# Rework of the tail of the second layer: gather windows, late-row slots with a zero-row default, and the order of the final output stores

A Trainium2 kernel in raw Bass, reviewed for correctness before it was run.

## The reference

~~~python
import numpy as np
import jax
import jax.numpy as jnp
def _softmax(x, axis=-1):
    return jax.nn.softmax(x, axis=axis)
def _gelu(x):
    return jax.nn.gelu(x, approximate=True)
def _silu(x):
    return jax.nn.silu(x)
def _sigmoid(x):
    return jax.nn.sigmoid(x)
def _layernorm(x, axis=-1, eps=1e-05):
    m = jnp.mean(x, axis=axis, keepdims=True)
    v = jnp.var(x, axis=axis, keepdims=True)
    return (x - m) / jnp.sqrt(v + eps)
def _scatter_add(tgt, idx, src, axis=0):
    return tgt.at[idx].add(src)
def _segment_sum(src, seg, n):
    return jax.ops.segment_sum(src, seg, n)
kernel_name = 'mk_adj_preln_d2_adj_r2_24ec30'
def setup_inputs(seed: int=0):
    np.random.seed(seed)
    _w = jnp.asarray
    def _rec_inputs():
        import jax
        import jax.numpy as jnp
        _gk = jax.random.key(seed)
        x = -0.000929 + 1 * jax.random.normal(jax.random.fold_in(_gk, 1), (8192, 64), jnp.float32)
        _w = (1.0 + jnp.arange(8192, dtype=jnp.float32)) ** (-0.5)
        _w = _w / _w.mean()
        _pij = jnp.clip(0.000244141 * _w[:, None] * _w[None, :], 0.0, 1.0)
        _a = jax.random.uniform(jax.random.fold_in(_gk, 2), (8192, 8192)) < _pij
        _a = jnp.logical_or(_a, jnp.eye(8192, dtype=bool))
        _af = _a.astype(jnp.float32)
        _af = _af * jax.random.uniform(jax.random.fold_in(_gk, 3), (8192, 8192), jnp.float32, 0.05, 1)
        adj = _af
        return (x, adj)
    x, adj = _rec_inputs()
    def _L0_gnn_setup():
        import jax, jax.numpy as jnp
        import numpy as np
        N, D, H = (8192, 64, 128)
        GAIN = 0.2
        key = jax.random.key(seed)
        ks = jax.random.split(key, 6)
        X = jax.random.normal(ks[0], (N, D), dtype=jnp.float32)
        t = jax.random.uniform(ks[1], (1,), dtype=jnp.float32)
        Wt = jax.random.uniform(ks[2], (N, N), dtype=jnp.float32)
        B = GAIN * jnp.eye(D, dtype=jnp.float32) + 0.01 * jax.random.normal(ks[3], (D, D), dtype=jnp.float32)
        W1 = jax.random.normal(ks[4], (D + 1, H), dtype=jnp.float32) * (1.0 / np.sqrt(D + 1))
        b1 = jnp.zeros((H,), dtype=jnp.float32)
        W2 = jax.random.normal(ks[5], (H, D), dtype=jnp.float32) * (1.0 / np.sqrt(H))
        b2 = jnp.zeros((D,), dtype=jnp.float32)
        return {'X': X, 't': t, 'Wt': Wt, 'B': B, 'W1': W1, 'b1': b1, 'W2': W2, 'b2': b2}
    _L0_gnn_all = _L0_gnn_setup()
    _L0_gnn_in = {k: v for k, v in _L0_gnn_all.items() if k in ('t', 'B', 'W1', 'b1', 'W2', 'b2')}
    del _L0_gnn_all
    def _L1_gnn_setup():
        import jax, jax.numpy as jnp
        import numpy as np
        N = 2048
        F = 64
        H = 8
        D = 8
        key = jax.random.key(seed)
        k1, k2, k3, k4, k5, k6 = jax.random.split(key, 6)
        X = jax.random.normal(k1, (N, F), dtype=jnp.float32)
        A = (jax.random.uniform(k2, (N, N)) < 0.01).astype(jnp.float32)
        A = jnp.maximum(A, jnp.eye(N, dtype=jnp.float32))
        lim_w = np.sqrt(6.0 / (F + H * D)).astype(np.float32)
        W = jax.random.uniform(k3, (F, H * D), minval=-lim_w, maxval=lim_w, dtype=jnp.float32)
        lim_a = np.sqrt(6.0 / (1 + H * D)).astype(np.float32)
        att_self = jax.random.uniform(k4, (H, D), minval=-lim_a, maxval=lim_a, dtype=jnp.float32)
        att_neigh = jax.random.uniform(k5, (H, D), minval=-lim_a, maxval=lim_a, dtype=jnp.float32)
        bias = jnp.zeros((H, D), dtype=jnp.float32)
        return {'X': X, 'A': A, 'W': W, 'att_self': att_self, 'att_neigh': att_neigh, 'bias': bias}
    _L1_gnn_all = _L1_gnn_setup()
    _L1_gnn_in = {k: v for k, v in _L1_gnn_all.items() if k in ('W', 'att_self', 'att_neigh', 'bias')}
    del _L1_gnn_all
    return {'x': x, 'adj': adj, 'L0_gnn_t': _L0_gnn_in['t'], 'L0_gnn_B': _L0_gnn_in['B'], 'L0_gnn_W1': _L0_gnn_in['W1'], 'L0_gnn_b1': _L0_gnn_in['b1'], 'L0_gnn_W2': _L0_gnn_in['W2'], 'L0_gnn_b2': _L0_gnn_in['b2'], 'L1_gnn_W': _L1_gnn_in['W'], 'L1_gnn_att_self': _L1_gnn_in['att_self'], 'L1_gnn_att_neigh': _L1_gnn_in['att_neigh'], 'L1_gnn_bias': _L1_gnn_in['bias']}
def reference(x, adj, L0_gnn_t, L0_gnn_B, L0_gnn_W1, L0_gnn_b1, L0_gnn_W2, L0_gnn_b2, L1_gnn_W, L1_gnn_att_self, L1_gnn_att_neigh, L1_gnn_bias):
    import jax
    import jax.numpy as jnp
    def _L0_gnn_ref(X, t, Wt, B, W1, b1, W2, b2):
        import jax, jax.numpy as jnp
        import numpy as np
        N, D, H = (8192, 64, 128)
        GAIN = 0.2
        n = X.shape[0]
        tcol = jnp.broadcast_to(t.reshape(1, 1), (n, 1))
        h = jnp.tanh(jnp.concatenate([X, tcol], axis=1) @ W1 + b1)
        u_intra = h @ W2 + b2
        XB = X @ B.T
        u_comm = Wt @ XB - jnp.sum(Wt, axis=1, keepdims=True) * XB
        return u_intra + u_comm
    def _L1_gnn_ref(X, A, W, att_self, att_neigh, bias):
        import jax, jax.numpy as jnp
        import numpy as np
        N = 2048
        F = 64
        H = 8
        D = 8
        feats = (X @ W).reshape(-1, H, D)
        a_self = jnp.einsum('nhd,hd->nh', feats, att_self)
        a_neigh = jnp.einsum('nhd,hd->nh', feats, att_neigh)
        scores = a_self.T[:, :, None] + a_neigh.T[:, None, :]
        scores = jax.nn.leaky_relu(scores, negative_slope=0.2)
        scores = scores + (-10000000000.0 * (1.0 - A))[None, :, :]
        attn = jax.nn.softmax(scores, axis=-1)
        out = jnp.einsum('hij,jhd->ihd', attn, feats)
        out = out + bias[None, :, :]
        out = out.reshape(-1, H * D)
        return jax.nn.relu(out)
    h = jnp.maximum(_layernorm(x, axis=-1), 0.0)
    x = x + _L0_gnn_ref(h, L0_gnn_t, adj, L0_gnn_B, L0_gnn_W1, L0_gnn_b1, L0_gnn_W2, L0_gnn_b2)
    h = jnp.maximum(_layernorm(x, axis=-1), 0.0)
    x = x + _L1_gnn_ref(h, adj, L1_gnn_W, L1_gnn_att_self, L1_gnn_att_neigh, L1_gnn_bias)
    return x
_drawn_inputs = setup_inputs
def setup_inputs(seed=0):
    import zlib
    import numpy as np
    out = dict(_drawn_inputs(seed))
    spreads = {'L0_gnn_b1': (0.0, 0.1), 'L0_gnn_b2': (0.0, 0.1), 'L1_gnn_bias': (0.0, 0.1)}
    factors = {}
    for name, (base, spread) in spreads.items():
        noise = np.random.default_rng([zlib.crc32(name.encode()), seed]).standard_normal(out[name].shape)
        drawn = base * np.exp(spread * noise) if base else spread * noise
        out[name] = jnp.asarray(drawn.astype(out[name].dtype))
    for name, factor in factors.items():
        out[name] = (out[name] * factor).astype(out[name].dtype)
    return out
~~~

## The kernel before

This version passed the check below.

Parts that the change does not touch are left out, as marked.

~~~python
from contextlib import ExitStack
import concourse.bass as bass
from concourse import mybir
F32 = mybir.dt.float32
F16 = mybir.dt.float16
I32 = mybir.dt.int32
U32 = mybir.dt.uint32
ALU = mybir.AluOpType
ACT = mybir.ActivationFunctionType
AX = mybir.AxisListType
P = 128
N = 8192
D = 64
HID = 128
HEADS, HD = 8, 8
NB = N // P
W = 512
S = N // W
TB = W // P
CB = 8
NC = NB // CB
RING = 4
HALF = CB * W // 2
PAIRED = (0, 1, 2, 5, 6, 7)
NPAIR = len(PAIRED)
PBUF = 2
CLS = 2
ROUND = 2.0 ** -10
FLOOR = 2.0 ** -14
QUAD = 32
FA = D + 2 * HEADS
EPS = 1e-5
SLOPE = 0.2
MASK = 1e10
LEAD = 505.0
HALF_SCORE = 50.0
SLOTS = 8
SPAN = 8192
WINDOWS = ((11, 0, 12), (12, 12, 28), (13, 28, 46), (14, 46, 48), (15, 48, 60))
EARLY = WINDOWS[-1][1]
SURE = 14
KEPT = SURE * TB
LATE = 15 * TB
def build(nc, x, adj, adj_t, w1, w1_t, b1, t_in, w2, b2, b_t, w_gat, w_gat_t, att_self, att_neigh, bias, out):
    with ExitStack() as ctx:
        def sb(name, shape, dt=F32):
            return ctx.enter_context(nc.sbuf_tensor(name, shape, dt))
        def pb(name, shape, dt=F32):
            return ctx.enter_context(nc.psum_tensor(name, shape, dt))
        def sem(name):
            return ctx.enter_context(nc.semaphore(name))
        raw_dram = nc.dram_tensor("raw_dram", (P, NB * D), F32, kind="Internal").ap()
        agg_dram = nc.dram_tensor("agg_dram", (N + P, D), F32, kind="Internal").ap()
        neigh_dram = nc.dram_tensor("neigh_dram", (HEADS, N), F32, kind="Internal").ap()
        ring = sb("ring", [P, RING * CB * W])
        gathered = sb("gathered", [P, NB, D])
        ones_cols = sb("ones_cols", [P, QUAD])
        h_t = sb("h_t", [P, N // 2])
        x_pb = sb("x_pb", [P, NB, D])
        x_tq = sb("x_tq", [P, NB, D])
        scores = sb("scores", [P, NB * 2 * HEADS])
# ... lines 62 to 99 left out
        top_cls = sb("top_cls", [P, TB, 8])
        idx_cls = sb("idx_cls", [P, TB, 8], U32)
        top_cand = sb("top_cand", [P, TB, 8])
        idx_cand = sb("idx_cand", [P, TB, 8], U32)
        cls_row = sb("cls_row", [P, TB, CLS], U32)
        cls_step = sb("cls_step", [P, TB])
        bound = sb("bound", [P, TB])
# ... lines 107 to 109 left out
        unsure_top = sb("unsure_top", [P, 8])
        unsure_int = sb("unsure_int", [P, 1], U32)
        unsure_s = sb("unsure_s", [P, 1], U32)
        unsure_k = sb("unsure_k", [P, 1], U32)
        unsure_cls = sb("unsure_cls", [P, CLS], U32)
        unsure_at = sb("unsure_at", [P, 1])
        unsure_node = sb("unsure_node", [P, 1])
        unsure_row = sb("unsure_row", [P, CLS], U32)
        unsure_cand = sb("unsure_cand", [P, CLS * NB])
        unsure_lead = sb("unsure_lead", [P, 8])
        unsure_idx = sb("unsure_idx", [P, 8], U32)
        unsure_step = sb("unsure_step", [P, 1])
        unsure_second = sb("unsure_second", [P, 1])
# ... lines 123 to 125 left out
        at_second = sb("at_second", [P, TB])
        in_class = sb("in_class", [P, TB])
        lead = sb("lead", [P, NB, 2])
        third = sb("third", [P, NB])
        best = sb("best", [P, NB], U32)
        gap = sb("gap", [P, 4, NB])
        good = sb("good", [P, 16])
        agg = sb("agg", [P, TB * D])
        agg_pre = sb("agg_pre", [P, TB * D])
        agg_last = sb("agg_last", [P, TB, D])
        is_late = sb("is_late", [P, LATE])
        late_key = sb("late_key", [P, LATE])
        late_span = sb("late_span", [P, LATE], I32)
        late_base = sb("late_base", [P, SLOTS], I32)
        late_none = sb("late_none", [P, SLOTS], I32)
        late_top = sb("late_top", [P, SLOTS])
        late_int = sb("late_int", [P, SLOTS], U32)
        late_s = sb("late_s", [P, SLOTS], U32)
        late_at = sb("late_at", [P, SLOTS])
        late_k = sb("late_k", [P, SLOTS], U32)
        late_from = sb("late_from", [P, SLOTS], U32)
        late_row = sb("late_row", [P, SLOTS], U32)
        late_agg = work[:, 0:SLOTS * D].rearrange("q (k d) -> q k d", d=D)
        flag = sb("flag", [1, 1], I32)
        acc = [pb(f"acc{i}", [P, W]) for i in range(2)]
        row_sums = pb("row_sums", [P, W])
        ps_hid = pb("ps_hid", [P, W])
        ps_acc = pb("ps_acc", [P, TB, 2 * D])
        ps_xb = pb("ps_xb", [P, TB, D])
        ps_turn = pb("ps_turn", [P, W])
        ps_feat = pb("ps_feat", [P, TB, FA])
        consts_in = sem("consts_in")
        att_in = sem("att_in")
        x_b2_done = sem("x_b2_done")
        x_in = [sem(f"x_in{k}") for k in range(2)]
        x_tq_in = sem("x_tq_in")
        pool_const = sem("pool_const")
        dve_const = sem("dve_const")
        w_ext_ready = sem("w_ext_ready")
# ... lines 165 to 224 left out
        best_done = sem("best_done")
        got = [sem(f"got{w}") for w in range(len(WINDOWS) + 1)]
        late_chain = sem("late_chain")
        late_ready = sem("late_ready")
        late_in = sem("late_in")
        late_out = sem("late_out")
# ... lines 231 to 235 left out
        out_done = sem("out_done")
        stored = sem("stored")
        sp_past = sem("sp_past")
        pool_past = sem("pool_past")
# ... lines 240 to 258 left out
        x_by_q = x.rearrange("(s q k) d -> q s (k d)", q=P, k=TB)
        out_by_q = out.rearrange("(s q k) d -> q s (k d)", q=P, k=TB)
        agg_by_q = agg_dram[0:N, :].rearrange("(s q k) d -> q s (k d)", q=P, k=TB)
        classes = adj.rearrange("i (p b) -> (i p) b", b=NB)
# ... lines 263 to 274 left out
        def _(sp):
            def load_x(k, b0, b1_):
                sp.dma_start(x_pb[:, b0:b1_, :], x_by_p[:, b0:b1_, :]).then_inc(x_in[k], 16)
            load_x(0, 0, 2 * CB)
            sp.dma_start(slot(0), adj_t[0]).then_inc(chunk_in[0], 16)
# ... lines 280 to 283 left out
                sp.wait_ge(pe_chunk, s * NC + (c - RING + 1))
                sp.wait_ge(half_done, s * NC + (c - RING + 1))
                sp.sem_inc(sp_past, 1)
                added = added_by(c - RING) if c >= RING else added_by(c + NC - RING) - NPAIR
                sp.wait_ge(pair_done, s * NPAIR + added)
                sp.sem_inc(sp_past, 1)
                src = adj_t[bass.ds(s * NC + c, 1)].rearrange("a p f -> (a p) f")
                sp.dma_start(slot(c), src).then_inc(chunk_in[c % RING], 16)
            def load_first(c):
                sp.wait_ge(pe_chunk, c - RING + 1)
                sp.wait_ge(half_done, c - RING + 1)
                sp.dma_start(slot(c), adj_t[c]).then_inc(chunk_in[c % RING], 16)
            for c in range(RING, NC):
                load_first(c)
            sp.dma_start(x_tq[:, :, :].rearrange("q (s k) d -> q s (k d)", k=TB), x_by_q).then_inc(x_tq_in, 16)
            with sp.Fori(1, S) as s:
                for c in range(NC):
                    load(s, c)
            sp.dma_start(out_by_q[:, S - 1, :], x_pb[:, 0:TB, :].rearrange("q k d -> q (k d)")).then_inc(stored, 16)
            sp.wait_ge(got[len(WINDOWS) - 1], 16 * (LATE - EARLY))
            sp.wait_ge(agg_last_ready, 2)
            sp.dma_start(agg_by_q[:, S - 1, :], agg_last[:, :, :].rearrange("q k d -> q (k d)")).then_inc(agg_last_stored, 16)
            def store(n, t0, t1):
                sp.wait_ge(out_done, n + 1)
                sp.dma_start(out_by_q[:, t0 // TB:t1 // TB, :],
                             gathered[:, t0:t1, :].rearrange("q (s k) d -> q s (k d)", k=TB)).then_inc(stored, 16)
            store(0, 0, EARLY)
            store(1, EARLY, LATE)
            sp.wait_ge(late_out, 16 * SLOTS)
            store(2, LATE, NB)
            sp.wait_ge(stored, 16 * 4)
            sp.wait_ge(raw_stored, 16 * S)
            sp.wait_ge(flag_done, 1)
            general = sp.value_load(flag[0:1, 0:1], min_val=0, max_val=1)
            with sp.If(general != 0):
                sp.wait_ge(gen_copied, NB // 4)
                sp.dma_start(neigh_dram, work[0:HEADS, 0:N]).then_inc(gen_neigh_stored, 16)
                sp.dma_start(gathered[:, :, :].rearrange("q t d -> q (t d)"), raw_dram).then_inc(gen_raw_in, 16)
                sp.wait_ge(gen_neigh_stored, 16)
                adj_rows = adj.rearrange("(s q k) j -> s k q j", q=P, k=TB)
                out_rows = out.rearrange("(s q k) d -> s k q d", q=P, k=TB)
                with sp.Fori(0, S) as s:
                    for k in range(TB):
                        ib = s * TB + k
                        sp.wait_ge(gen_head, s * (TB * HEADS) + (k * HEADS + 1))
                        sp.sem_inc(sp_past, 1)
                        sp.dma_start(ring[:, 0:N], adj_rows[bass.ds(s, 1), k].rearrange("a q j -> (a q) j"))\
                            .then_inc(gen_row_in, 16)
                        with sp.Fori(0, HEADS) as h:
# ... lines 333 to 343 left out
        def _(pool):
            for n, (dst, value) in enumerate(((ones[:, :], 1.0), (eps[:, :], EPS), (ones_cols[:, :], 1.0),
                                              (head_mask[:, :], 1.0), (b_t_diag[:, :], 0.0), (w_ext[:, :], 0.0), (w1_sb[:, :], 0.0),
                                              (ident[:, :], 0.0))):
                pool.memset(dst, value).then_inc(pool_const, 1)
                pool.wait_ge(pool_const, n + 1)
            pool.affine_select(out=ident[:, :], in_=ident[:, :], compare_op=ALU.not_equal, fill=1.0,
                               base=0, pattern=[[-1, P]], channel_multiplier=1).then_inc(pool_const, 1)
            pool.wait_ge(pool_const, 9)
            pool.affine_select(out=head_mask[:, :], in_=head_mask[:, :], compare_op=ALU.is_ge, fill=0.0,
                               base=0, pattern=[[-HD, HEADS]], channel_multiplier=1).then_inc(pool_const, 1)
            pool.wait_ge(pool_const, 10)
            pool.affine_select(out=head_mask[:, :], in_=head_mask[:, :], compare_op=ALU.is_ge, fill=0.0,
                               base=HD - 1, pattern=[[HD, HEADS]], channel_multiplier=-1)\
                .then_inc(pool_const, 1)
            pool.wait_ge(pool_const, 11)
            pool.iota(node[:, :].rearrange("q (s k) -> q s k", k=TB), pattern=[[W, S], [1, TB]], base=0,
                      channel_multiplier=TB)\
                .then_inc(pool_const, 1)
            def load_weights():
                for dst, src in ((w_gat_t_sb[:, :], w_gat_t), (w1_sb[0:D, 0:HID], w1), (w1_sb[D:P, HID:2 * HID], w1), (w2_sb[:, :], w2),
                                 (hid_bias[:, 0:1], b1), (hid_bias[:, 1:2], w1_t),
                                 (hid_bias[:, 2:3], t_in.to_broadcast([HID, 1])),
                                 (b_t_twice[0:D, :], b_t), (b_t_twice[D:P, :], b_t),
                                 (b_t_diag[0:D, 0:D], b_t), (b_t_diag[D:P, D:2 * D], b_t),
                                 (b2_row[:, :], b2.to_broadcast([P, D])),
                                 (w_ext[0:D, 0:D], w_gat), (w_ext[D:P, FA:FA + D], w_gat), (bias_row[:, :], bias.to_broadcast([P, D]))):
                    pool.dma_start(dst, src).then_inc(consts_in, 16)
                pool.dma_start(att_col[:, 0:1], att_self).then_inc(att_in, 16)
                pool.dma_start(att_col[:, 1:2], att_neigh).then_inc(att_in, 16)
            pool.wait_ge(pool_const, 12)
            load_weights()
            pool.memset(agg[:, :], 0.0).then_inc(pool_const, 1)
            pool.iota(late_span[:, :], pattern=[[-SPAN, LATE]], base=(NB - 1) * SPAN, channel_multiplier=0).then_inc(pool_const, 1)
            pool.iota(late_base[:, :], pattern=[[0, SLOTS]], base=(S - 1) * W + TB - 1, channel_multiplier=TB)\
                .then_inc(pool_const, 1)
            pool.iota(late_none[:, :], pattern=[[0, SLOTS // TB], [SPAN, TB]], base=0, channel_multiplier=0).then_inc(pool_const, 1)
            pool.iota(span_t[:, :], pattern=[[-P * P, KEPT]], base=(NB - 1) * P * P, channel_multiplier=0).then_inc(pool_const, 1)
            pool.wait_ge(pool_const, 17)
            for z in range(WINDOWS[0][0], S):
                pool.dma_start(agg_by_q[:, z, :], agg[:, :]).then_inc(zero_stored, 16)
            pool.dma_start(agg_dram[N:N + P, :], agg[:, 0:D]).then_inc(zero_stored, 16)
            pool.wait_ge(consts_in, 16 * 15)
            pool.wait_ge(x_tq_in, 16)
            pool.wait_ge(zero_stored, 16 * (S - WINDOWS[0][0] + 1))
            def add_b2(s):
                x1 = x_tq[:, bass.ds(s * TB, TB), :]
                pool.tensor_tensor(x1, x1, b2_row[:, :].unsqueeze(1).to_broadcast([P, TB, D]),
                                   ALU.add).then_inc(x_b2_done, 1)
            def store_agg(s):
                pool.wait_ge(agg_ready, s + 1)
                pool.dma_start(agg_by_q[:, bass.ds(s, 1), :].rearrange("q a f -> q (a f)"), agg[:, :]).then_inc(agg_stored, 16)
            def fetch_rows(k0, k1, cls=1):
                for k in range(k0, k1):
                    for g in range(cls):
                        pool.indirect_dma_start(
                            out=cand[:, k, g * NB:(g + 1) * NB], out_offset=None, in_=classes,
                            in_offset=bass.IndirectOffsetOnAxis(ap=cls_row[:, k, g:g + 1], axis=0),
                        ).then_inc(cand_in, 16)
            def fetch_candidates(s, k0=0, k1=TB, cls=1):
                pool.wait_ge(cls_row_done, s + 1)
                pool.sem_inc(pool_past, 1)
                fetch_rows(k0, k1, cls)
            def gather(w, t0, t1):
                pool.wait_ge(best_done, (t1 + TB - 1) // TB)
                for t in range(t0, t1):
                    pool.indirect_dma_start(
                        out=gathered[:, t, :], out_offset=None, in_=agg_dram,
                        in_offset=bass.IndirectOffsetOnAxis(ap=best[:, t:t + 1], axis=0),
                    ).then_inc(got[w], 16)
            add_b2(0)
            fetch_candidates(0)
            add_b2(1)
            n0 = WINDOWS[0][0]
            with pool.Fori(1, n0) as s:
                add_b2(s + 1)
                store_agg(s - 1)
                fetch_candidates(s)
            for w, (known, t0, t1) in enumerate(WINDOWS[:-1]):
                cls = 1 if known < SURE else CLS
                add_b2(known + 1)
                fetch_candidates(known, 0, TB // 2, cls)
                if w:
                    pool.wait_ge(got[w - 1], 16 * (WINDOWS[w - 1][2] - WINDOWS[w - 1][1]))
                store_agg(known - 1)
                fetch_rows(TB // 2, TB, cls)
                pool.wait_ge(agg_stored, 16 * known)
                gather(w, t0, t1)
            pool.wait_ge(unsure_row_done, 1)
            for g in range(CLS):
                pool.indirect_dma_start(
                    out=unsure_cand[:, g * NB:(g + 1) * NB], out_offset=None, in_=classes,
                    in_offset=bass.IndirectOffsetOnAxis(ap=unsure_row[:, g:g + 1], axis=0),
                ).then_inc(unsure_in, 16)
            w = len(WINDOWS) - 1
            pool.wait_ge(got[w - 1], 16 * (WINDOWS[w - 1][2] - WINDOWS[w - 1][1]))
            store_agg(S - 2)
            fetch_candidates(S - 1, 0, TB, CLS)
            pool.wait_ge(agg_stored, 16 * (S - 1))
            gather(w, WINDOWS[w][1], WINDOWS[w][2])
            pool.wait_ge(agg_last_stored, 16)
            pool.wait_ge(late_ready, 2)
            for k in range(SLOTS):
                pool.indirect_dma_start(
                    out=late_agg[:, k, :], out_offset=None, in_=agg_dram,
                    in_offset=bass.IndirectOffsetOnAxis(ap=late_from[:, k:k + 1], axis=0),
                ).then_inc(late_in, 16)
            gather(len(WINDOWS), LATE, LATE + 2)
            pool.wait_ge(late_in, 16 * SLOTS)
            pool.wait_ge(stored, 16 * 3)
            def scatter(k):
                pool.indirect_dma_start(
                    out=out, out_offset=bass.IndirectOffsetOnAxis(ap=late_row[:, k:k + 1], axis=0),
                    in_=late_agg[:, k, :], in_offset=None, compute_op=ALU.add,
                ).then_inc(late_out, 16)
            for k in range(TB):
                scatter(k)
            gather(len(WINDOWS), LATE + 2, NB)
            pool.wait_ge(late_out, 16 * TB)
            for k in range(TB, SLOTS):
                scatter(k)
        @block.scalar
        def _(act):
            act.wait_ge(pool_const, 12)
            def square(g):
                act.wait_ge(pro_centred, g + 1)
                if g >= 2:
                    act.wait_ge(pro_var, g - 1)
                act.activation(squares[g % 2][:, :], x_pb[:, g * CB:(g + 1) * CB, :].rearrange("p b d -> p (b d)"),
                               ACT.Square).then_inc(pro_squared, 1)
            def deviation(g):
                act.wait_ge(pro_var, g + 1)
                act.activation(pstat[:, 3, g * CB:(g + 1) * CB], pstat[:, 2, g * CB:(g + 1) * CB], ACT.Sqrt,
                               bias=eps[:, :], scale=1.0 / D).then_inc(pro_std, 1)
            def place(g):
                act.wait_ge(pro_turned, g + 1)
# ... lines 480 to 510 left out
            def rectify(s, first):
                if first:
                    act.wait_ge(zero_stored, 16 * (S - WINDOWS[0][0] + 1))
                else:
                    act.wait_ge(agg_stored, s * 16)
# ... lines 516 to 606 left out
        def _(dve):
            def constants():
                dve.wait_ge(consts_in, 16 * 15)
                dve.wait_ge(att_in, 32)
                dve.wait_ge(pool_const, 12)
                for k in range(2):
                    dve.tensor_scalar(att_diag[:, k * HEADS:(k + 1) * HEADS], head_mask[:, :], att_col[:, k:k + 1],
                                      None, ALU.mult).then_inc(dve_const, 1)
                dve.tensor_tensor(hid_bias[:, 3:4], hid_bias[:, 1:2], hid_bias[:, 2:3], ALU.mult)\
                    .then_inc(dve_const, 1)
# ... lines 617 to 624 left out
            def centre(g):
                b = slice(g * CB, (g + 1) * CB)
                dve.wait_ge(x_in[g >= 2], 16)
                dve.tensor_reduce(pstat[:, 0, b], x_pb[:, b, :], AX.X, ALU.add).then_inc(pro_chain, 1)
                dve.wait_ge(pro_chain, 2 * g + 1)
                dve.tensor_scalar(pstat[:, 1, b], pstat[:, 0, b], -1.0 / D, None, ALU.mult).then_inc(pro_chain, 1)
                dve.wait_ge(pro_chain, 2 * g + 2)
                dve.tensor_tensor(x_pb[:, b, :], x_pb[:, b, :], wide(pstat[:, 1, b], CB), ALU.add)\
# ... lines 633 to 713 left out
            def search_both(s):
# ... lines 715 to 719 left out
                dve.scalar_tensor_tensor(cls_step[:, :], idx_cls[:, :, 1], -1.0, idx_cls[:, :, 0], ALU.add, ALU.subtract)\
                    .then_inc(pick_two, 1)
                dve.scalar_tensor_tensor(in_class[:, :], idx_cls[:, :, 0], float(NB), idx_cand[:, :, 0], ALU.mult, ALU.add)\
                    .then_inc(pick_two, 1)
                dve.wait_ge(pick_two, n * 3 + 1)
                dve.scalar_tensor_tensor(at_second[:, :], idx_cand[:, :, 0], float(NB), cls_step[:, :], ALU.is_ge, ALU.mult)\
                    .then_inc(pick_two, 1)
                dve.wait_ge(pick_two, n * 3 + 3)
                dve.scalar_tensor_tensor(best[:, ts], at_second[:, :], float(NB), in_class[:, :], ALU.mult, ALU.add)\
                    .then_inc(best_done, 1)
            def unsure_rows():
                dve.wait_ge(best_done, SURE)
                dve.wait_ge(pool_const, 17)
                dve.tensor_tensor(unsure_key[:, :], classes_of[:, :], span_t[:, :], ALU.add).then_inc(unsure_chain, 1)
                dve.tensor_reduce(good[:, 6:7], unsure[:, :], AX.X, ALU.add).then_inc(unsure_chain, 1)
# ... lines 735 to 740 left out
                dve.wait_ge(unsure_chain, 5)
                dve.tensor_scalar(unsure_s[:, :], unsure_int[:, :], 14, NB - TB, ALU.logical_shift_right, ALU.bitwise_and)\
                    .then_inc(unsure_chain, 1)
                dve.tensor_scalar(unsure_k[:, :], unsure_int[:, :], 14, TB - 1, ALU.logical_shift_right, ALU.bitwise_and)\
                    .then_inc(unsure_chain, 1)
                dve.tensor_scalar(unsure_cls[:, 0:1], unsure_int[:, :], 7, P - 1, ALU.logical_shift_right, ALU.bitwise_and)\
                    .then_inc(unsure_chain, 1)
                dve.tensor_scalar(unsure_cls[:, 1:2], unsure_int[:, :], P - 1, None, ALU.bitwise_and).then_inc(unsure_chain, 1)
                dve.wait_ge(unsure_chain, 9)
                dve.scalar_tensor_tensor(unsure_at[:, :], unsure_s[:, :], -float(P), late_base[:, 0:1], ALU.mult, ALU.add)\
                    .then_inc(unsure_chain, 1)
                dve.wait_ge(unsure_chain, 10)
                dve.tensor_tensor(unsure_node[:, :], unsure_at[:, :], unsure_k[:, :], ALU.subtract).then_inc(unsure_chain, 1)
                dve.wait_ge(unsure_chain, 11)
                dve.scalar_tensor_tensor(unsure_row[:, :], unsure_node[:, :].to_broadcast([P, CLS]), float(P), unsure_cls[:, :],
                                         ALU.mult, ALU.add).then_inc(unsure_row_done, 1)
            def resolve_unsure():
# ... lines 758 to 763 left out
                dve.wait_ge(unsure_chain, 14)
                dve.scalar_tensor_tensor(unsure_second[:, :], unsure_idx[:, 0:1], float(NB), unsure_step[:, :], ALU.is_ge, ALU.mult)\
                    .then_inc(unsure_chain, 1)
                dve.scalar_tensor_tensor(unsure_first[:, :], unsure_cls[:, 0:1], float(NB), unsure_idx[:, 0:1], ALU.mult, ALU.add)\
                    .then_inc(unsure_chain, 1)
                dve.wait_ge(unsure_chain, 16)
                dve.scalar_tensor_tensor(unsure_move[:, :], unsure_second[:, :], float(NB), unsure_first[:, :], ALU.mult, ALU.add)\
                    .then_inc(unsure_chain, 1)
                dve.wait_ge(unsure_chain, 17)
                dve.tensor_scalar(unsure_move[:, :], unsure_move[:, :], -float(N), None, ALU.add).then_inc(unsure_done, 1)
            def residual(s):
                x1 = x_tq[:, bass.ds(s * TB, TB), :]
# ... lines 776 to 787 left out
                dve.wait_ge(chain, c0 + 3)
                dve.tensor_scalar(stat[:, 1, :], stat[:, 0, :], -1.0 / D, None, ALU.mult).then_inc(chain, 1)
                dve.wait_ge(chain, c0 + 4)
                dve.tensor_tensor(cen[:, :, :], x1, wide(stat[:, 1, :], TB), ALU.add).then_inc(h1_centred, 1)
# ... lines 792 to 847 left out
            dve.wait_ge(best_done, S - 1)
            for known, t0, t1 in WINDOWS:
                dve.tensor_scalar(is_late[:, t0:t1], best[:, t0:t1], float(known * W), None, ALU.is_ge)\
                    .then_inc(late_chain, 1)
            dve.tensor_tensor(late_key[:, :], best[:, 0:LATE], late_span[:, :], ALU.add).then_inc(late_chain, 1)
            resolve_unsure()
            scale_h1(S - 1)
            n = len(WINDOWS) + 2
            dve.wait_ge(unsure_done, 1)
            dve.wait_ge(late_chain, n - 1)
            dve.scalar_tensor_tensor(late_key[:, 0:KEPT], unsure[:, :], unsure_move[:, :], late_key[:, 0:KEPT], ALU.mult, ALU.add)\
                .then_inc(late_chain, 1)
            dve.wait_ge(late_chain, n)
            dve.tensor_tensor(late_key[:, :], late_key[:, :], is_late[:, :], ALU.mult).then_inc(late_chain, 1)
            dve.tensor_reduce(good[:, 4:5], is_late[:, :], AX.X, ALU.add).then_inc(late_chain, 1)
            dve.wait_ge(late_chain, n + 1)
            dve.max(late_top[:, :], late_key[:, :]).then_inc(late_chain, 1)
            dve.wait_ge(late_chain, n + 3)
            dve.tensor_tensor(late_int[:, :], late_top[:, :], late_none[:, :], ALU.max).then_inc(late_chain, 1)
            dve.wait_ge(late_chain, n + 4)
            dve.tensor_scalar(late_from[:, :], late_int[:, :], SPAN - 1, None, ALU.bitwise_and).then_inc(late_ready, 1)
            dve.tensor_scalar(late_s[:, :], late_int[:, :], 13, NB - TB, ALU.logical_shift_right, ALU.bitwise_and)\
                .then_inc(late_chain, 1)
            dve.tensor_scalar(late_k[:, :], late_int[:, :], 13, TB - 1, ALU.logical_shift_right, ALU.bitwise_and)\
                .then_inc(late_chain, 1)
            dve.wait_ge(late_chain, n + 6)
            dve.scalar_tensor_tensor(late_at[:, :], late_s[:, :], -float(P), late_base[:, :], ALU.mult, ALU.add)\
                .then_inc(late_chain, 1)
            dve.wait_ge(late_chain, n + 7)
            dve.tensor_tensor(late_row[:, :], late_at[:, :], late_k[:, :], ALU.subtract).then_inc(late_ready, 1)
            dve.wait_ge(feat_ready, S)
            dve.tensor_tensor(agg_last[:, :, :], ps_feat[:, :, 0:D], bias_row[:, :].unsqueeze(1).to_broadcast([P, TB, D]),
                              ALU.add).then_inc(agg_last_ready, 1)
            dve.wait_ge(agg_last_ready, 1)
            dve.tensor_scalar(agg_last[:, :, :], agg_last[:, :, :], 0.0, None, ALU.max).then_inc(agg_last_ready, 1)
            def add_x1(t0, t1):
                dve.tensor_tensor(gathered[:, t0:t1, :], gathered[:, t0:t1, :], x_tq[:, t0:t1, :], ALU.add)\
                    .then_inc(out_done, 1)
            for w in range(len(WINDOWS) - 1):
                dve.wait_ge(got[w], 16 * (WINDOWS[w][2] - WINDOWS[w][1]))
            add_x1(0, EARLY)
            search_both(S - 1)
            dve.wait_ge(got[len(WINDOWS) - 1], 16 * (LATE - EARLY))
            add_x1(EARLY, LATE)
            dve.wait_ge(third_kept, S)
            dve.wait_ge(lead_kept, S)
            dve.tensor_scalar(gap[:, 0, :], third[:, :], 1.0 + ROUND, None, ALU.mult).then_inc(third_chain, 1)
            dve.wait_ge(third_chain, 1)
            dve.scalar_tensor_tensor(gap[:, 0, :], third[:, :], 1.0 - ROUND, gap[:, 0, :], ALU.mult, ALU.max)\
# ... lines 897 to 907 left out
            dve.tensor_scalar(good[:, 8:10], unsure_lead[:, 0:2], -1.0, MASK, ALU.add, ALU.mult).then_inc(third_chain, 1)
            dve.tensor_scalar(good[:, 10:11], good[:, 6:7], 0.5, MASK, ALU.is_lt, ALU.mult).then_inc(third_chain, 1)
            dve.wait_ge(third_chain, 6)
            dve.tensor_tensor(good[:, 11:12], good[:, 8:9], good[:, 9:10], ALU.subtract).then_inc(third_chain, 1)
            dve.tensor_scalar(good[:, 12:13], good[:, 6:7], 1.0, None, ALU.is_le).then_inc(third_chain, 1)
            dve.wait_ge(third_chain, 8)
            dve.tensor_tensor(good[:, 11:12], good[:, 11:12], good[:, 10:11], ALU.max).then_inc(third_chain, 1)
# ... lines 915 to 924 left out
            dve.wait_ge(end_chain, 6)
            dve.scalar_tensor_tensor(good[:, 5:6], good[:, 4:5], float(SLOTS), good[:, 2:3], ALU.is_le, ALU.mult)\
                .then_inc(end_chain, 1)
            dve.wait_ge(end_chain, 7)
            dve.scalar_tensor_tensor(good[:, 3:4], good[:, 1:2], HALF_SCORE, good[:, 5:6], ALU.is_le, ALU.mult)\
                .then_inc(good_done, 1)
            dve.wait_ge(good_count, 1)
            dve.tensor_scalar(flag[:, :], ps_hid[0:1, 0:1], P - 0.5, None, ALU.is_lt).then_inc(flag_done, 1)
            dve.wait_ge(got[len(WINDOWS)], 16 * (NB - LATE))
            add_x1(LATE, NB)
            dve.wait_ge(flag_done, 1)
            general = dve.value_load(flag[0:1, 0:1], min_val=0, max_val=1)
            with dve.If(general != 0):
                dve.wait_ge(late_out, 16 * SLOTS)
                row, neigh, sc = ring[:, 0:N], ring[:, N:2 * N], work[:, 0:N]
                for g in range(NB // 4):
                    dve.wait_ge(gen_turned, g + 1)
                    dve.tensor_copy(work[0:HEADS, g * W:(g + 1) * W].rearrange("h (q k) -> h k q", k=TB),
                                    acc[g % 2][0:HEADS, :].rearrange("h (k q) -> h k q", k=TB)).then_inc(gen_copied, 1)
                dve.wait_ge(out_done, 3)
                dve.wait_ge(stored, 16 * 4)
                dve.sem_inc(gen_head, 1)
                with dve.Fori(0, NB) as ib:
                    dve.wait_ge(gen_row_in, ib * 16 + 16)
                    dve.tensor_scalar(row, row, -1.0, MASK, ALU.add, ALU.mult).then_inc(gen_mask, 1)
                    with dve.Fori(0, HEADS) as h:
                        n = ib * HEADS + h
                        c0 = n * 7
                        dve.wait_ge(gen_neigh_in, n * 16 + 16)
                        dve.tensor_copy(gap[:, 3, 0:1], scores[:, bass.ds(ib * (2 * HEADS) + h, 1)]).then_inc(gen_chain, 1)
                        dve.wait_ge(gen_chain, c0 + 1)
                        dve.tensor_scalar(sc, neigh, gap[:, 3, 0:1], None, ALU.add).then_inc(gen_chain, 1)
                        dve.wait_ge(gen_chain, c0 + 2)
                        dve.scalar_tensor_tensor(sc, sc, SLOPE, sc, ALU.mult, ALU.max).then_inc(gen_chain, 1)
                        dve.wait_ge(gen_chain, c0 + 3)
                        dve.wait_ge(gen_mask, ib * 2 + 1)
                        dve.tensor_tensor(sc, sc, row, ALU.add).then_inc(gen_chain, 1)
                        dve.wait_ge(gen_chain, c0 + 4)
                        dve.tensor_reduce(gap[:, 0, 0:1], sc, AX.X, ALU.max).then_inc(gen_chain, 1)
                        dve.wait_ge(gen_chain, c0 + 5)
                        dve.tensor_scalar(gap[:, 1, 0:1], gap[:, 0, 0:1], -1.0, None, ALU.mult).then_inc(gen_max, 1)
                        for g in range(NB // 4):
                            dve.wait_ge(gen_p_turned, n * (NB // 4) + g + 1)
# ... lines 968 to 973 left out
                        dve.tensor_scalar(cen[:, 0:1, :].rearrange("q a d -> q (a d)")[:, bass.ds(h * HD, HD)],
                                          ps_hid[:, 0:HD], gap[:, 3, 1:2], None, ALU.mult).then_inc(gen_chain, 1)
                        dve.wait_ge(gen_chain, c0 + 7)
                        dve.sem_inc(gen_head, 1)
# ... lines 978 to 983 left out
        def _(pe):
            def turn_first(g):
                if g >= 2:
                    pe.wait_ge(pro_h, g - 1)
                for j in range(CB // 2):
                    pair = x_pb[:, g * CB + 2 * j:g * CB + 2 * j + 2, :].rearrange("p b d -> p (b d)")
                    last = pe.transpose(pro_banks[g % 2][:, j * P:(j + 1) * P], pair, ident[:, :])
                last.then_inc(pro_turned, 1)
            def arrived(s, c):
                pe.wait_ge(chunk_in[c % RING], s * (16 * NC // RING) + 16 * (c // RING + 1))
            def products(c):
                for b in range(CB):
                    at = (b % 2) * D
                    last = pe.matmul(acc[0][at:at + D, :], x_pb[:, c * CB + b, :], slot(c)[:, b * W:(b + 1) * W],
                                     start=(c == 0 and b < 2), stop=(c == NC - 1 and b >= CB - 2))
                return last
# ... lines 1000 to 1083 left out
            pe.sem_inc(pair_used, NPAIR)
            pe.wait_ge(pool_const, 3)
            for c in range(NC):
                arrived(0, c)
# ... lines 1088 to 1092 left out
                if c == 0:
                    pe.wait_ge(pool_const, 12)
                turn_first(c)
            pe.wait_ge(dve_const, 2)
# ... lines 1097 to 1146 left out
def kernel(x, adj, L0_gnn_t, L0_gnn_B, L0_gnn_W1, L0_gnn_b1, L0_gnn_W2, L0_gnn_b2,
# ... lines 1148 to 1174 left out
    ins = [nc.dram_tensor(n, a.shape, mybir.dt.from_np(a.dtype), kind="ExternalInput").ap() for n, a in arrays.items()]
    out = nc.dram_tensor("out", (N, D), F32, kind="ExternalOutput").ap()
# ... lines 1177 to 1180 left out
~~~

## The change

The change moves more nodes into the early gather windows and runs the last window only after every strip of `agg_dram` is stored, so nodes 52 to 59 need no correction for a late neighbour. Empty late slots now point at strip 14 and add the zero row `N`, where they used to add an arbitrary row into strip 15. Strip 15 of `out` therefore needs neither a placeholder store nor a store held back behind the scatters. This lets the final store go out as soon as its rows are summed, while the accumulate DMAs are still running.

~~~diff
--- before.py
+++ after.py
@@ -35,9 +35,9 @@
 LEAD = 505.0
 HALF_SCORE = 50.0
 SLOTS = 8
 SPAN = 8192
-WINDOWS = ((11, 0, 12), (12, 12, 28), (13, 28, 46), (14, 46, 48), (15, 48, 60))
+WINDOWS = ((11, 0, 14), (12, 14, 30), (13, 30, 48), (14, 48, 52), (16, 52, 60))
 EARLY = WINDOWS[-1][1]
 SURE = 14
 KEPT = SURE * TB
 LATE = 15 * TB
@@ -140,8 +140,10 @@
         late_none = sb("late_none", [P, SLOTS], I32)
         late_top = sb("late_top", [P, SLOTS])
         late_int = sb("late_int", [P, SLOTS], U32)
         late_s = sb("late_s", [P, SLOTS], U32)
+        late_low = sb("late_low", [P, SLOTS], U32)
+        late_empty = sb("late_empty", [P, SLOTS])
         late_at = sb("late_at", [P, SLOTS])
         late_k = sb("late_k", [P, SLOTS], U32)
         late_from = sb("late_from", [P, SLOTS], U32)
         late_row = sb("late_row", [P, SLOTS], U32)
@@ -298,21 +300,21 @@
             sp.dma_start(x_tq[:, :, :].rearrange("q (s k) d -> q s (k d)", k=TB), x_by_q).then_inc(x_tq_in, 16)
             with sp.Fori(1, S) as s:
                 for c in range(NC):
                     load(s, c)
-            sp.dma_start(out_by_q[:, S - 1, :], x_pb[:, 0:TB, :].rearrange("q k d -> q (k d)")).then_inc(stored, 16)
-            sp.wait_ge(got[len(WINDOWS) - 1], 16 * (LATE - EARLY))
+            known, t0, t1 = WINDOWS[-2]
+            sp.wait_ge(got[len(WINDOWS) - 2], 16 * (t1 - t0))
             sp.wait_ge(agg_last_ready, 2)
             sp.dma_start(agg_by_q[:, S - 1, :], agg_last[:, :, :].rearrange("q k d -> q (k d)")).then_inc(agg_last_stored, 16)
             def store(n, t0, t1):
                 sp.wait_ge(out_done, n + 1)
                 sp.dma_start(out_by_q[:, t0 // TB:t1 // TB, :],
                              gathered[:, t0:t1, :].rearrange("q (s k) d -> q s (k d)", k=TB)).then_inc(stored, 16)
             store(0, 0, EARLY)
             store(1, EARLY, LATE)
+            store(2, LATE, NB)
             sp.wait_ge(late_out, 16 * SLOTS)
-            store(2, LATE, NB)
-            sp.wait_ge(stored, 16 * 4)
+            sp.wait_ge(stored, 16 * 3)
             sp.wait_ge(raw_stored, 16 * S)
             sp.wait_ge(flag_done, 1)
             general = sp.value_load(flag[0:1, 0:1], min_val=0, max_val=1)
             with sp.If(general != 0):
@@ -376,9 +378,9 @@
             pool.memset(agg[:, :], 0.0).then_inc(pool_const, 1)
             pool.iota(late_span[:, :], pattern=[[-SPAN, LATE]], base=(NB - 1) * SPAN, channel_multiplier=0).then_inc(pool_const, 1)
             pool.iota(late_base[:, :], pattern=[[0, SLOTS]], base=(S - 1) * W + TB - 1, channel_multiplier=TB)\
                 .then_inc(pool_const, 1)
-            pool.iota(late_none[:, :], pattern=[[0, SLOTS // TB], [SPAN, TB]], base=0, channel_multiplier=0).then_inc(pool_const, 1)
+            pool.iota(late_none[:, :], pattern=[[0, SLOTS // TB], [SPAN, TB]], base=TB * SPAN, channel_multiplier=0).then_inc(pool_const, 1)
             pool.iota(span_t[:, :], pattern=[[-P * P, KEPT]], base=(NB - 1) * P * P, channel_multiplier=0).then_inc(pool_const, 1)
             pool.wait_ge(pool_const, 17)
             for z in range(WINDOWS[0][0], S):
                 pool.dma_start(agg_by_q[:, z, :], agg[:, :]).then_inc(zero_stored, 16)
@@ -439,27 +441,26 @@
             pool.wait_ge(got[w - 1], 16 * (WINDOWS[w - 1][2] - WINDOWS[w - 1][1]))
             store_agg(S - 2)
             fetch_candidates(S - 1, 0, TB, CLS)
             pool.wait_ge(agg_stored, 16 * (S - 1))
-            gather(w, WINDOWS[w][1], WINDOWS[w][2])
             pool.wait_ge(agg_last_stored, 16)
             pool.wait_ge(late_ready, 2)
             for k in range(SLOTS):
                 pool.indirect_dma_start(
                     out=late_agg[:, k, :], out_offset=None, in_=agg_dram,
                     in_offset=bass.IndirectOffsetOnAxis(ap=late_from[:, k:k + 1], axis=0),
                 ).then_inc(late_in, 16)
-            gather(len(WINDOWS), LATE, LATE + 2)
+            gather(w, EARLY, LATE)
+            gather(len(WINDOWS), LATE, NB)
             pool.wait_ge(late_in, 16 * SLOTS)
-            pool.wait_ge(stored, 16 * 3)
+            pool.wait_ge(stored, 16 * 2)
             def scatter(k):
                 pool.indirect_dma_start(
                     out=out, out_offset=bass.IndirectOffsetOnAxis(ap=late_row[:, k:k + 1], axis=0),
                     in_=late_agg[:, k, :], in_offset=None, compute_op=ALU.add,
                 ).then_inc(late_out, 16)
             for k in range(TB):
                 scatter(k)
-            gather(len(WINDOWS), LATE + 2, NB)
             pool.wait_ge(late_out, 16 * TB)
             for k in range(TB, SLOTS):
                 scatter(k)
         @block.scalar
@@ -862,19 +863,21 @@
             dve.tensor_reduce(good[:, 4:5], is_late[:, :], AX.X, ALU.add).then_inc(late_chain, 1)
             dve.wait_ge(late_chain, n + 1)
             dve.max(late_top[:, :], late_key[:, :]).then_inc(late_chain, 1)
             dve.wait_ge(late_chain, n + 3)
+            dve.tensor_scalar(late_empty[:, :], late_top[:, :], 0.5, float(N), ALU.is_lt, ALU.mult).then_inc(late_chain, 1)
             dve.tensor_tensor(late_int[:, :], late_top[:, :], late_none[:, :], ALU.max).then_inc(late_chain, 1)
-            dve.wait_ge(late_chain, n + 4)
-            dve.tensor_scalar(late_from[:, :], late_int[:, :], SPAN - 1, None, ALU.bitwise_and).then_inc(late_ready, 1)
+            dve.wait_ge(late_chain, n + 5)
+            dve.tensor_scalar(late_low[:, :], late_int[:, :], SPAN - 1, None, ALU.bitwise_and).then_inc(late_chain, 1)
             dve.tensor_scalar(late_s[:, :], late_int[:, :], 13, NB - TB, ALU.logical_shift_right, ALU.bitwise_and)\
                 .then_inc(late_chain, 1)
             dve.tensor_scalar(late_k[:, :], late_int[:, :], 13, TB - 1, ALU.logical_shift_right, ALU.bitwise_and)\
                 .then_inc(late_chain, 1)
-            dve.wait_ge(late_chain, n + 6)
+            dve.wait_ge(late_chain, n + 8)
+            dve.tensor_tensor(late_from[:, :], late_low[:, :], late_empty[:, :], ALU.add).then_inc(late_ready, 1)
             dve.scalar_tensor_tensor(late_at[:, :], late_s[:, :], -float(P), late_base[:, :], ALU.mult, ALU.add)\
                 .then_inc(late_chain, 1)
-            dve.wait_ge(late_chain, n + 7)
+            dve.wait_ge(late_chain, n + 9)
             dve.tensor_tensor(late_row[:, :], late_at[:, :], late_k[:, :], ALU.subtract).then_inc(late_ready, 1)
             dve.wait_ge(feat_ready, S)
             dve.tensor_tensor(agg_last[:, :, :], ps_feat[:, :, 0:D], bias_row[:, :].unsqueeze(1).to_broadcast([P, TB, D]),
                               ALU.add).then_inc(agg_last_ready, 1)
@@ -941,9 +944,9 @@
                     dve.wait_ge(gen_turned, g + 1)
                     dve.tensor_copy(work[0:HEADS, g * W:(g + 1) * W].rearrange("h (q k) -> h k q", k=TB),
                                     acc[g % 2][0:HEADS, :].rearrange("h (k q) -> h k q", k=TB)).then_inc(gen_copied, 1)
                 dve.wait_ge(out_done, 3)
-                dve.wait_ge(stored, 16 * 4)
+                dve.wait_ge(stored, 16 * 3)
                 dve.sem_inc(gen_head, 1)
                 with dve.Fori(0, NB) as ib:
                     dve.wait_ge(gen_row_in, ib * 16 + 16)
                     dve.tensor_scalar(row, row, -1.0, MASK, ALU.add, ALU.mult).then_inc(gen_mask, 1)
~~~

## The check

The check is the build for the chip, then a run in the instruction-level simulator with its race detector on. The run must end, and the outputs must be finite and agree with the reference within bounds. The ways it can end:

A. it passes
B. a data race: two accesses to the same memory (SBUF, PSUM or DRAM) that nothing orders, a PSUM bank conflict among them
C. a semaphore race: a wait that different increments can meet, or an increment or clear that is not ordered with a wait and can change what the wait sees
D. deadlock or hang: instructions wait on each other for ever, whether the build finds the cycle, the simulator stops, or the run times out
E. NaN or inf turns up in an output or on the way
F. wrong values: finite, but they differ from the reference by more than the check allows
G. a read of memory that was never written or still holds another tile's data, or an access out of bounds
H. the build refuses the kernel: no space, an operand or instruction that the hardware rules do not allow, or a check of the builder such as low-precision accumulation
I. the chip stops the program with an error

## The review, before the run

**Windows and `got` counts.** The windows cover 0–14–30–48–52–60 without holes, and `EARLY` is 52, divisible by `TB`, so the store slices are strips 0:13 and 13:15. `got[3]` receives 4×16, and SP and Pool both wait for 64. `got[4]` receives 8×16, which equals `16 * (LATE - EARLY)`. `got[5]` receives 4×16. Safe.

**`agg_dram`.** The store of strip 15 waits for `got[3]`, and Pool waits for `got[w - 1]` before issuing each later window, so earlier gathers are covered. Window 4 and the late fetch follow `agg_stored` 240 and `agg_last_stored` 16. Safe.

**Deadlock.** Pool's last gather needs `best_done` 16 from `search_both(S - 1)`. The candidates for that search are fetched earlier on Pool, and `add_x1(0, EARLY)` before it needs only `got[0..3]`. SP's agg store needs `got[3]` and `agg_last_ready`. No cycle.

**`late_chain`.** n = 7. After `max` the count is n+3; `late_empty` and `late_int` bring n+5; `late_low`, `late_s` and `late_k` bring n+8; `late_at` brings n+9. Every wait matches, and one in-order engine does all the increments. `late_from` and `late_row` bring `late_ready` to 2.

**Slot values.** `late_none` is now 4..7 × 8192, decoding to t = 59..56. For j = 0 the row is 7683 + 4q − 512, which lies in strip 14. Real keys come only from t ≤ 55, because a known count of 16 makes only an index ≥ 8192 late and the unsure picks end at `KEPT` = 56. They are at least 65536, above 57344, so `max` never drops one. Empty slots read row 0 + 8192, which was zeroed. Values stay below 2^24. That unsure picks carry index `N` is inferred from the subtraction in `unsure_move`.

**Scatters.** Slots 0–3 hit different rows per partition. Slots 4–7 may repeat the empty rows but wait for `late_out` 64. Rows lie in strips 0–14 and `store(2)` writes strip 15, so the bytes are disjoint. A detector that treats an indirect write as covering all of `out` could still object.

**`stored`: least trust.** Three SP DMAs increment this one semaphore: `store(0)`, `store(1)` and `store(2)`. Pool now runs `pool.wait_ge(stored, 16 * 2)` before it accumulates into the rows of the first two.

In the old code, `store(2)` came after `sp.wait_ge(late_out, 16 * SLOTS)`. The scatters therefore came first, and only three DMAs could ever feed Pool's wait for 48. The total was exact.

Now `store(2)` needs only `out_done` 3. That comes from `add_x1(LATE, NB)` after `got[5]`, whose gathers Pool issues before its `stored` wait. SP does not wait for `store(1)` to land, and nothing places `store(2)` after Pool's wait. Up to 48 increments can arrive, and 32 can be 16 from `store(0)` plus 16 from `store(2)`, or 16 + 8 + 8.

The Trainium skill's DMA page says completion is not FIFO per issuing engine, and that DMAs sharing a semaphore can fill each other's count. The wait therefore does not prove that `store(1)` has landed. A scatter into strips 13–14 could read and write under it.

The DVE work between `out_done` 2 and 3 probably hides this in time, but it is no ordering. Elsewhere the kernel gives separately awaited groups their own semaphores (`x_in[k]`, `chunk_in[...]`, `got[w]`).

**Final waits.** `stored` 48 on SP and DVE matches three stores. No hidden use of `stored` can be checked.

**Numerics.** The late count per partition looks close to eight. An overflow sets the flag and takes the general path, which is slow rather than wrong.

Chances: A 0.22, B 0.10, C 0.58, D 0.03, E 0.01, F 0.03, G 0.01, H 0.01, I 0.01.

Forecast: C

## The result

The version failed with a semaphore race.

~~~text
SemaphoreRace: SP (I-202) increments semaphore 189:stored from 32 to 48 and is not ordered after Pool (I-873)'s wait for it >= 32, which can be met by SP (I-198) (incremented it to 16), SP (I-200) (incremented it to 32) and also by SP (I-200) (incremented it to 32) and this update: on hardware the wait may pass after either.
~~~

## The repair

A later version passed the same check. Against the failing version:

~~~diff
--- before.py
+++ after.py
@@ -231,18 +231,19 @@
         late_in = sem("late_in")
         late_out = sem("late_out")
         end_chain = sem("end_chain")
         third_chain = sem("third_chain")
         good_done = sem("good_done")
         good_count = sem("good_count")
         flag_done = sem("flag_done")
         out_done = sem("out_done")
         stored = sem("stored")
+        last_stored = sem("last_stored")
         sp_past = sem("sp_past")
         pool_past = sem("pool_past")
         dve_past = sem("dve_past")
         pe_past = sem("pe_past")
         act_past = sem("act_past")
         gen_turned = sem("gen_turned")
         gen_copied = sem("gen_copied")
         gen_neigh_stored = sem("gen_neigh_stored")
         gen_row_in = sem("gen_row_in")
@@ -299,27 +300,28 @@
                 load_first(c)
             sp.dma_start(x_tq[:, :, :].rearrange("q (s k) d -> q s (k d)", k=TB), x_by_q).then_inc(x_tq_in, 16)
             with sp.Fori(1, S) as s:
                 for c in range(NC):
                     load(s, c)
             known, t0, t1 = WINDOWS[-2]
             sp.wait_ge(got[len(WINDOWS) - 2], 16 * (t1 - t0))
             sp.wait_ge(agg_last_ready, 2)
             sp.dma_start(agg_by_q[:, S - 1, :], agg_last[:, :, :].rearrange("q k d -> q (k d)")).then_inc(agg_last_stored, 16)
-            def store(n, t0, t1):
+            def store(n, t0, t1, done):
                 sp.wait_ge(out_done, n + 1)
                 sp.dma_start(out_by_q[:, t0 // TB:t1 // TB, :],
-                             gathered[:, t0:t1, :].rearrange("q (s k) d -> q s (k d)", k=TB)).then_inc(stored, 16)
-            store(0, 0, EARLY)
-            store(1, EARLY, LATE)
-            store(2, LATE, NB)
+                             gathered[:, t0:t1, :].rearrange("q (s k) d -> q s (k d)", k=TB)).then_inc(done, 16)
+            store(0, 0, EARLY, stored)
+            store(1, EARLY, LATE, stored)
+            store(2, LATE, NB, last_stored)
             sp.wait_ge(late_out, 16 * SLOTS)
-            sp.wait_ge(stored, 16 * 3)
+            sp.wait_ge(stored, 16 * 2)
+            sp.wait_ge(last_stored, 16)
             sp.wait_ge(raw_stored, 16 * S)
             sp.wait_ge(flag_done, 1)
             general = sp.value_load(flag[0:1, 0:1], min_val=0, max_val=1)
             with sp.If(general != 0):
                 sp.wait_ge(gen_copied, NB // 4)
                 sp.dma_start(neigh_dram, work[0:HEADS, 0:N]).then_inc(gen_neigh_stored, 16)
                 sp.dma_start(gathered[:, :, :].rearrange("q t d -> q (t d)"), raw_dram).then_inc(gen_raw_in, 16)
                 sp.wait_ge(gen_neigh_stored, 16)
                 adj_rows = adj.rearrange("(s q k) j -> s k q j", q=P, k=TB)
@@ -939,19 +941,20 @@
             general = dve.value_load(flag[0:1, 0:1], min_val=0, max_val=1)
             with dve.If(general != 0):
                 dve.wait_ge(late_out, 16 * SLOTS)
                 row, neigh, sc = ring[:, 0:N], ring[:, N:2 * N], work[:, 0:N]
                 for g in range(NB // 4):
                     dve.wait_ge(gen_turned, g + 1)
                     dve.tensor_copy(work[0:HEADS, g * W:(g + 1) * W].rearrange("h (q k) -> h k q", k=TB),
                                     acc[g % 2][0:HEADS, :].rearrange("h (k q) -> h k q", k=TB)).then_inc(gen_copied, 1)
                 dve.wait_ge(out_done, 3)
-                dve.wait_ge(stored, 16 * 3)
+                dve.wait_ge(stored, 16 * 2)
+                dve.wait_ge(last_stored, 16)
                 dve.sem_inc(gen_head, 1)
                 with dve.Fori(0, NB) as ib:
                     dve.wait_ge(gen_row_in, ib * 16 + 16)
                     dve.tensor_scalar(row, row, -1.0, MASK, ALU.add, ALU.mult).then_inc(gen_mask, 1)
                     with dve.Fori(0, HEADS) as h:
                         n = ib * HEADS + h
                         c0 = n * 7
                         dve.wait_ge(gen_neigh_in, n * 16 + 16)
                         dve.tensor_copy(gap[:, 3, 0:1], scores[:, bass.ds(ib * (2 * HEADS) + h, 1)]).then_inc(gen_chain, 1)
~~~

## Which parts matter

Each of these was run through the same check:

- only the part of the repair at lines 240 to 240 (from `sp_past = sem("sp_past")`) of the failing version: failed with a semaphore race, as before
- the repair without its part at lines 308 to 316 (from `def store(n, t0, t1):`) of the failing version: failed with a semaphore race, as before
- the repair without its part at lines 948 to 948 (from `dve.wait_ge(stored, 16 * 3)`) of the failing version: passed the check

## Why

**The fault.** Three SP stores of `out` increment one semaphore, `stored`, by 16 each: `store(0, 0, EARLY)`, `store(1, EARLY, LATE)` and the moved `store(2, LATE, NB)`. Pool waits with `pool.wait_ge(stored, 16 * 2)` before its accumulating scatters. That wait is meant to say that the first two stores have landed. With three possible contributors of 16, a value of 32 says only that two stores' worth of increments arrived, not whose.

**Why the third can arrive in time.** `store(2)` waits only for `out_done` 3, which `add_x1(LATE, NB)` supplies. That add waits for `got[len(WINDOWS)]`, whose gathers Pool issues in `gather(len(WINDOWS), LATE, NB)`, before its own wait on `stored`. Nothing after that wait feeds back into `store(2)`. SP does not wait for `store(0)` or `store(1)` to land before issuing it. No edge therefore puts the third increment after Pool's wait.

**The message.** In the printed code `stored` has exactly three incrementing DMAs, in the code order `store(0)`, `store(1)`, `store(2)`. By the values 16, 32 and 48 they are SP I-198, I-200 and I-202. The tool says that Pool I-873's wait for 32 can be met by I-198 and I-200, or by I-200 together with I-202. In the second case `store(0)` is the one that has not landed.

**Why the earlier version was clean.** A placeholder store of strip 15, `store(0)` and `store(1)` fed Pool's wait for 48, and all three were needed. `store(2)` came after `sp.wait_ge(late_out, 16 * SLOTS)`. The scatters that raise `late_out` come after Pool's wait, so the fourth increment was ordered behind it. The change dropped the placeholder, lowered the wait to 32 and moved `store(2)` ahead of the `late_out` wait. The move removed the ordering.

**What removes it.** The working lines are `store(2, LATE, NB, last_stored)` and the `done` argument of `store`. `stored` then totals 32, so Pool's wait needs both of its stores in full. The declaration `last_stored = sem("last_stored")` only makes that possible; alone it failed as before. The repair without the part at lines 308 to 316 also failed as before. The repair without the part at line 948 passed, so the declaration and the SP part together are enough for this check.

Inside the SP part, the waits `sp.wait_ge(stored, 16 * 2)` and `sp.wait_ge(last_stored, 16)` keep the end of the program consistent. A wait for 48 would never be met once `stored` stops at 32. That split was not run.

The DVE lines have nothing to do with the message. They sit under `dve.If(general != 0)`. Without them that branch would wait for `stored` 48 for ever, yet the run without them ended, so the branch was evidently not taken on the check's inputs. They are needed for the general path, which is not run.

**Cure or silence.** It is a cure. After the repair the count proves that both stores landed. The scatters need no wait for `store(2)`: it writes strip 15, and the late rows decode to strips 0 to 14.

**Not settled.** No run shows wrong output from this race.

## On a chip

It could do harm on a chip, though no hardware run is shown. The Trainium skill's page "DMA: Bandwidth & Descriptors" states that DMA completion is not FIFO per issuing engine, that DMAs sharing a semaphore can fill each other's count, and that a plain write landing inside an accumulating DMA's read and write of the same bytes is lost. A scatter that starts while `store(0)` or `store(1)` is still in flight could therefore leave wrong rows in `out`; the DVE work before `out_done` 3 may make this unlikely but orders nothing.

## The review in hindsight

The review was right, and it named the place before the run. The deciding step was to list every DMA that can feed Pool's wait and compare the total with the threshold: "Up to 48 increments can arrive, and 32 can be 16 from `store(0)` plus 16 from `store(2)`". It backed this by following `store(2)` back through `out_done` 3 and `got[5]` to gathers that Pool issues before its wait. Comparing with the old order, where `late_out` held `store(2)` back, showed what the move had removed.

One real gap is small. The review concluded only that the wait "does not prove that `store(1)` has landed" and limited the harm to strips 13–14. The three increments are alike, so `store(0)` may equally be the missing one. That is the pair the tool printed, I-200 with I-202, and it exposes strips 0 to 12 as well.

The remark that the late count "looks close to eight" rests on no count in the review, and the argument for the forecast does not use it.

## What to carry to other kernels

When a DMA is moved earlier, or a wait on a shared semaphore is lowered, list every DMA that can increment that semaphore before the wait passes. If the threshold is smaller than their total, and the issuer of an uncounted transfer has not waited for the counted ones to land, the wait does not say which transfers landed. Issue order on one engine does not repair this, so give a transfer that is awaited separately its own semaphore. Then recount every other wait on the old semaphore, including those in branches that the check's inputs never enter.
